# A change to a kernel

A Trainium2 kernel in raw Bass. Each change is traced through the code before it is run; then its result is given, and at the end why.

## The inputs

From the reference program:

~~~python
kernel_name = 'mk_xattn_ffn_d4_seqx_r8_8e31cc'
~~~

The reference program's inputs, by name, type and shape:

~~~text
x: float32 [32, 128, 128]
ctx_2048: float32 [32, 128, 256]
itok_Bx1_68_817: int32 [32, 1]
mask_BxS2_if0: int32 [32, 128]
mask_BxS2_ik0: int32 [32, 128]
mask_BxS2_fk1: float32 [32, 128]
L0_xattn_b: float32 [128]
L0_ffn_w1: float32 [8, 128, 512]
L0_ffn_w2: float32 [8, 512, 128]
L1_xattn_W_in: float32 [128, 128]
L1_xattn_b_in: float32 [128]
L1_xattn_g_res: float32 [128]
L1_xattn_g_init: float32 [256]
L1_ffn_attention_mask: float32 [4, 1, 512, 512]
L1_ffn_position_ids: int32 [4, 512]
L1_ffn_router_w: float32 [128, 1]
L1_ffn_router_b: float32 [1]
L1_ffn_wq: float32 [128, 128]
L1_ffn_wk: float32 [128, 128]
L1_ffn_wv: float32 [128, 128]
L1_ffn_wo: float32 [128, 128]
L1_ffn_w1: float32 [128, 512]
L1_ffn_w2: float32 [512, 128]
L1_ffn_ln1: float32 [128]
L1_ffn_ln2: float32 [128]
L2_xattn_b: float32 [1]
L2_ffn_w1: float32 [512, 128]
L2_ffn_conv_w: float32 [512, 1, 3]
L2_ffn_conv_b: float32 [512]
L2_ffn_w2: float32 [128, 512]
L3_xattn_W_src: float32 [256, 256]
L3_xattn_b_src: float32 [256]
L3_xattn_W_tgt: float32 [128, 128]
L3_xattn_b_tgt: float32 [128]
L3_xattn_W_out: float32 [128, 256]
L3_xattn_b_out: float32 [128]
L3_ffn_norm1_w: float32 [128]
L3_ffn_norm2_w: float32 [128]
L3_ffn_Wq: float32 [128, 128]
L3_ffn_Wdkv: float32 [64, 128]
L3_ffn_Wuk: float32 [128, 64]
L3_ffn_Wuv: float32 [128, 64]
L3_ffn_Wo: float32 [128, 128]
L3_ffn_ln_g: float32 [64]
L3_ffn_ln_b: float32 [64]
L3_ffn_gate_w: float32 [4, 128]
L3_ffn_gate_b: float32 [4]
L3_ffn_W1: float32 [4, 512, 128]
L3_ffn_b1: float32 [4, 512]
L3_ffn_W2: float32 [4, 128, 512]
L3_ffn_b2: float32 [4, 128]
~~~

## The kernel

This version passes the check below. Parts that the changes do not touch are left out, as marked.

~~~python
import itertools
from contextlib import ExitStack
import numpy as np
import concourse.bass as bass
from concourse import mybir
F32 = mybir.dt.float32
BF16 = mybir.dt.bfloat16
I32 = mybir.dt.int32
ALU = mybir.AluOpType
ACT = mybir.ActivationFunctionType
AX = mybir.AxisListType
B, S, D = 32, 128, 128
C = 2 * D
# ... lines 14 to 28 left out
def steps(engine, count, work):
    last = max(lag for lag, _ in work)
    def step(items):
        for lag, stage in work:
            if lag in items:
                stage(*items[lag])
    whole_steps(engine, count, last, step)
# ... lines 36 to 38 left out
def wait_reuse(engine, signal, item, depth, per_item=1):
    if isinstance(item, int) and item < depth:
        return
    semaphore, begun = signal
    engine.wait_ge(semaphore, item * per_item + (begun - (depth - 1) * per_item))
class Link:
    def __init__(self, engine, signal, item, per_item):
        self.engine, self.per_item, self.n = engine, per_item, 0
        self.sem, begun = signal
# ... lines 48 to 71 left out
class Seq:
    def __init__(self, engine, signal, counts):
        self.engine, self.sem, self.counts = engine, signal, counts
# ... lines 75 to 77 left out
    def count(self, instruction):
        self.counts[self.sem] = self.counts.get(self.sem, 0) + 1
# ... lines 80 to 83 left out
def build(nc, t_in, out):
    with ExitStack() as ctx_:
        sems = {}
        def sem(name):
            if name not in sems:
                sems[name] = ctx_.enter_context(nc.semaphore(name))
            return sems[name]
        begun = {}
        def after(name, n=0):
            return sem(name), n + begun.get(name, 0)
# ... lines 94 to 96 left out
        ctx_all = sb("ctx_all", [S, B, C])
        q_all = sb("q_all", [S, B, D])
        kv_all = sb("kv_all", [S, B, C])
        ident = sb("ident", [128, 128])
# ... lines 101 to 112 left out
        ps = ctx_.enter_context(nc.psum_tensor("ps", [128, 8, 512], F32))
# ... lines 114 to 123 left out
        probs = sb("probs", [128, 2, 16 * 128])
# ... lines 125 to 149 left out
        def moments_vector(dve, kind, stats=None, n=B, beside=None):
            c = moments_taken["v"] = moments_taken.get("v", 0) + 1
# ... lines 152 to 163 left out
            if beside == "ctx":
# ... lines 165 to 182 left out
        def table_for(act, function):
            act.wait_ge(sem("ones_set"), 1)
            at = moments_taken["table"] = moments_taken.get("table", -1) + 1
            nc.scalar.activation(table_junk[:, at:at + 1], ones[:, 0:1], function)
        def moments_scalar(act, n=B):
            c = moments_taken["s"] = moments_taken.get("s", 0) + 1
# ... lines 189 to 191 left out
        def norm(dst, b, k=None):
            return nc.vector.tensor_scalar(dst, x_all[:, b, :], mean_all[:, bass.ts(b, 1)], inv_all[:, bass.ts(b, 1)],
# ... lines 194 to 244 left out
        def done(engine, name, item, count, each=1):
# ... lines 246 to 250 left out
        def attention_vector(dve, L, count, heads, normalise, post):
# ... lines 252 to 324 left out
            def add_post(b, k):
                dve.wait_ge(*after("last_turned" if L in LOW else "first_turned", b + 8))
                stream = {"L1": x1_tiles, "L3": x_all, "L4": z_all}[L]
                dst = stream[:, b, :]
                nc.vector.tensor_tensor(dst, dst, product_at(L), ALU.add).then_inc(sem("x_updated"), 1)
# ... lines 330 to 363 left out
        def attention_gpsimd(pool, L, count, heads, raw):
# ... lines 365 to 387 left out
            def copy_v(b, k):
                src = ctx_all[:, b, D:C] if raw else kv_all[:, b, D:C]
# ... lines 390 to 396 left out
            def cut(b, k, u):
                part = probs[:, k % 2, 8 * u * 128:8 * (u + 1) * 128].rearrange("p (h q) -> p h q", h=8)
# ... lines 399 to 409 left out
            steps(pool, count, work)
        def attention_scalar(act, L, count, heads, raw, post):
# ... lines 412 to 432 left out
            def exps(b, k, u):
                done(act, "weighted", b - 2, count)
                bias = bias_col[:, BIASES.index(L), bass.ts(b, 1)] if L in BIASES else 0.0
                if final_jobs(L) == 1:
                    act.wait_ge(*after("scores", b * 2 + 2))
                    pair = 2 * final_pair(b)
                    nc.scalar.activation(probs[:, k % 2, 0:4 * N].rearrange("p (a n) -> p a n", a=2),
                                         ps[:, pair:pair + 2, 0:2 * N], ACT.Exp, bias=bias).then_inc(sem("probs_ready"), 1)
                    return
                if final_jobs(L) == 4:
                    for g in (2 * u, 2 * u + 1):
                        act.wait_ge(*after("scores", b * 4 + (g + 2) % 4 + 1))
                        nc.scalar.activation(probs[:, k % 2, N * g:N * (g + 1)], ps[:, final_bank(L, b, g), 0:N],
# ... lines 446 to 448 left out
                nc.scalar.activation(probs[:, k % 2, 2 * N * u:2 * N * (u + 1)].rearrange("p (a n) -> p a n", a=2),
# ... lines 450 to 454 left out
            def square(b, k):
# ... lines 456 to 458 left out
                nc.scalar.activation(q_all[:, 16 + 2 * (b % 8):18 + 2 * (b % 8), :].rearrange("p a d -> p (a d)"),
                                     ctx_all[:, b, :], ACT.Square, accum_out=ctx_sq[:, b:b + 1]
# ... lines 461 to 480 left out
        def attention_tensor(pe, L, count, heads, mask_parts, mask, post_w):
# ... lines 482 to 486 left out
            def key_rows(b):
                return ctx_all[:, b, 0:D] if raw else qk_tiles[:, b, 128:256] if L == "L1" else kv_all[:, b, 0:D]
# ... lines 489 to 507 left out
            def halves(r_item, s_item, u):
# ... lines 509 to 535 left out
                if r_item is not None:
# ... lines 537 to 557 left out
                    for i in range(per):
                        for g in r_groups:
                            bank, at = raw_at(L, b, g, N)
                            dst = ps[:, bank, at + 128 * i:at + 128 * i + 128]
                            last = nc.tensor.matmul(dst, qTm[rows_of(g), k, 128 * i:128 * i + 128], kT[rows_of(g), k, :],
# ... lines 563 to 565 left out
                if s_item is not None:
                    b, k = s_item
                    for i in range(per):
                        for g in s_groups:
                            bank, at = final_at(L, b, g, N)
                            dst = ps[:, bank, at + 128 * i:at + 128 * i + 128]
                            last = nc.tensor.matmul(dst, sel_max[rows_of(g), i, :], nmT[rows_of(g), k, :], start=False,
# ... lines 573 to 604 left out
            def turns(items):
# ... lines 606 to 629 left out
                def first_part():
# ... lines 631 to 641 left out
                    if post and item(7):
                        b, k = item(7)
                        done(pe, "o_scaled", b, count)
                        last = nc.tensor.transpose(ps[:, 6, 256:384], o_sb[:, k % 2, :], ident[:])
                    if item(1):
# ... lines 647 to 651 left out
                        nc.tensor.transpose(ps[:, 6, 0:128], query_rows(b, k), ident[:])
                        last = nc.tensor.transpose(ps[:, 6, 128:256], key_rows(b), ident[:])
# ... lines 654 to 683 left out
            def weighted(b, k):
# ... lines 685 to 692 left out
                for half in (1, 0):
# ... lines 694 to 698 left out
                    for i in range(deep):
                        for j in range(4):
                            h = half * G + deep * j + i
                            last = nc.tensor.matmul(ps[32 * j:32 * j + 32, 7, 128 * half:128 * half + 128],
                                                    v_tile(k % 2, heads, 4 * half + j, i),
                                                    probs[:, k % 2, 128 * h:128 * h + 128], start=i == 0,
                                                    stop=i == deep - 1)
                last.then_inc(sem("weighted"), 1)
            def step(items):
                second = 5 if BANKS[L] == "items" else 4
                if 2 in items or second in items:
                    halves(items.get(2), items.get(second), 0)
# ... lines 711 to 714 left out
                if 2 in items or 4 in items:
                    halves(items.get(2), items.get(4), 1)
# ... lines 717 to 743 left out
        route_tmp = probs[:, 0, 0:512].rearrange("p (k d) -> p k d", k=RING)
        route_row = probs[0:B, 1, 0:640]
# ... lines 746 to 760 left out
        mg = probs[:, 1, 1536:2048].rearrange("p (t s) -> p t s", t=TILES)
# ... lines 762 to 776 left out
        w_src = sb("w_src", [128, 2, 256])
# ... lines 778 to 793 left out
        z_all = ctx_all[:, 16:32, :].rearrange("p a b -> p (a b)").rearrange("p (b d) -> p b d", b=B)
        inv_ln = ctx_inv
        phase_no = {}
        def phase_end(engine):
            n = phase_no.get(engine, 0) + 1
            phase_no[engine] = n
            engine.drain().then_inc(sem("phase_done"), 1)
            engine.wait_ge(sem("phase_done"), 5 * n)
        def turn_rows(pe):
            def stage(b, k):
                pe.wait_ge(*after("normed", b + 1))
                wait_reuse(pe, after("rowT"), b, 2)
                nc.tensor.transpose(ps[:, k % 2, 0:128], row32[:, k % 2, :], ident[:]).then_inc(sem("turned"), 1)
            return stage
        def turn_x(pe):
            def stage(b, k):
                wait_reuse(pe, after("rowT"), b, 2)
                nc.tensor.transpose(ps[:, k % 2, 0:128], x_all[:, b, :], ident[:]).then_inc(sem("turned"), 1)
            return stage
        def take_rows(act, scale=1.0, dst=None):
            def stage(b, k):
                act.wait_ge(*after("turned", b + 1))
                wait_reuse(act, after("used"), b, 2)
                to = rowT[:, k % 2, :] if dst is None else dst(k)
                nc.scalar.activation(to, ps[:, k % 2, 0:128], ACT.Copy, scale=scale).then_inc(sem("rowT"), 1)
            return stage
# ... lines 820 to 834 left out
        def ffn0_vector(dve):
# ... lines 836 to 839 left out
            steps(dve, B, [(3, add), (4, lambda b, k: measure(dve, after("added"), b))])
# ... lines 841 to 843 left out
        def ffn0_scalar(act):
# ... lines 845 to 850 left out
            steps(act, B, [(1, take_rows(act))])
        def ffn0_tensor(pe):
# ... lines 853 to 862 left out
            steps(pe, B, [(1, turn_x(pe)), (2, multiply)])
# ... lines 864 to 902 left out
        def depool_scalar(act):
# ... lines 904 to 912 left out
            def norm_b(b, k):
# ... lines 914 to 922 left out
            steps(act, B, [(0, spread_lens), (3, norm_b), (4, take_matrix), (4, take_row)])
        def depool_gpsimd(pool):
            def take_patch(b, k):
                wait_reuse(pool, after("used"), b, 2)
                nc.gpsimd.tensor_tensor(patch[:, k % 2, :], ctx_all[:, b, 0:D], g_init[:],
                                        ALU.mult).then_inc(sem("dp_patch"), 1)
            steps(pool, B, [(3, take_patch)])
        def depool_tensor(pe):
# ... lines 931 to 945 left out
            def total(b, k):
# ... lines 947 to 950 left out
                dst = ps[:, 2 + k % 2, 0:128]
                nc.tensor.matmul(dst, rowT[:, k % 2, :], wg[:], start=True, stop=False)
                nc.tensor.matmul(dst, onesb[0:3, :], bias_rows[:, 0:128], start=False, stop=False)
                nc.tensor.matmul(dst, spread[:, k % 2, :], patch[:, k % 2, :], start=False,
                                 stop=True).then_inc(sem("used"), 1)
            def turn(b, k):
                pe.wait_ge(*after("normed", b + 1))
                wait_reuse(pe, after("rowT"), b, 1)
                nc.tensor.transpose(ps[:, 0, 0:128], row32[:, k % 2, :], ident[:]).then_inc(sem("turned"), 1)
            steps(pe, B, [(0, ends), (2, counts), (4, matrix), (4, turn), (5, total)])
        xd_all = q_all
        def route_vector(dve):
# ... lines 963 to 987 left out
            steps(dve, B, [(0, weigh)])
# ... lines 989 to 1008 left out
        def route_scalar(act):
            act.wait_ge(sem("rt_shift"), 1)
            def norm_b(b, k):
                nc.scalar.activation(xd_all[:, b, :], x_all[:, b, :], ACT.Identity, bias=shift_all[:, bass.ts(b, 1)],
                                     scale=inv_all[:, bass.ts(b, 1)]).then_inc(sem("rt_normed"), 1)
            steps(act, B, [(0, norm_b)])
            act.wait_ge(sem("ga_angles"), 1)
            nc.scalar.activation(small[:, 64:96], small[:, 0:32], ACT.Sin).then_inc(sem("ga_sines"), 1)
        def route_tensor(pe):
            pe.wait_ge(sem("rt_wcol"), 1)
            nc.tensor.matmul(ps[0:B, 4, 0:128], wcol[:], ident[:], start=True, stop=True).then_inc(sem("rt_wT"), 1)
            pe.wait_ge(sem("rt_coded"), 1)
            nc.tensor.matmul(ps[:, 5, 0:B], route_row[:, 384:512], ident[0:B, 0:B], start=True, stop=True)
            nc.tensor.matmul(ps[:, 5, B:2 * B], route_row[:, 512:640], ident[0:B, 0:B], start=True,
                             stop=True).then_inc(sem("rt_turned"), 1)
        qD, kvD = q_all, kv_all
        def gather_tensor(pe):
# ... lines 1026 to 1055 left out
            for T in range(TILES):
                last = nc.tensor.transpose(ps[:, 6, 128 * T:128 * T + 128], x1_rows[:, T, :], ident[:])
# ... lines 1058 to 1075 left out
        def gather_vector(dve):
# ... lines 1077 to 1110 left out
            m = probs[:, 0, 0:512].rearrange("p (t s) -> p t s", t=TILES)
# ... lines 1112 to 1118 left out
            for T in range(TILES):
# ... lines 1120 to 1124 left out
                a, c_, d, e = (probs[:, 1, 512 * (T % 2) + 128 * i:512 * (T % 2) + 128 * i + 128].rearrange(
# ... lines 1126 to 1137 left out
        hidden = probs[:, 0, :].rearrange("p (c t) -> p c t", c=4)
        pairT = probs[:, 1, 0:1024].rearrange("p (o t) -> p o t", o=2)
        def expand_tensor(pe):
            for o in range(2):
                for T in range(TILES):
                    pairs = pick_pair[:, o, 4 * T:4 * T + 4, :].rearrange("p h n -> p (h n)")
                    last = nc.tensor.transpose(ps[:, 4 + o, 128 * T:128 * T + 128], pairs, ident[:])
            last.then_inc(sem("ex_pickT"), 1)
            pe.wait_ge(sem("ex_normed"), 1)
            for T in range(TILES):
                last = nc.tensor.transpose(ps[:, 6, 128 * T:128 * T + 128], x1_rows[:, T, :], ident[:])
# ... lines 1149 to 1199 left out
                dve.wait_ge(sem("ex_scattered"), T + 1)
                part = x_all[:, T * PER_TILE:(T + 1) * PER_TILE, :].rearrange("p (j o) d -> p j (o d)", o=2)
                V.tensor_tensor(part, part, ps[:, 4 * (T % 2):4 * (T % 2) + 4, 0:256], ALU.add).then_inc(sem("ex_added"), 1)
                if T:
                    measure_tile(T - 1)
            measure_tile(TILES - 1)
        def bit_vector(dve):
            def norm_b(b, k):
                wait_reuse(dve, after("turned"), b, 2)
                link = Link(dve, after("link"), b, 6)
                m, r = mv[:, k % 2, :], row32[:, k % 2, :]
                yield link.count(norm(r, b))
                yield link.count(nc.vector.tensor_reduce(m[:, 3:4], r, AX.X, ALU.max, apply_absolute_value=True))
                yield link.count(nc.vector.tensor_scalar(m[:, 3:4], m[:, 3:4], 1e-5, 1.0 / 127.0, ALU.max, ALU.mult))
                yield link.count(nc.vector.reciprocal(m[:, 4:5], m[:, 3:4]))
                yield link.count(nc.vector.tensor_scalar(r, r, m[:, 4:5], MAGIC, ALU.mult, ALU.add))
                yield link.count(nc.vector.tensor_scalar(r, r, MAGIC, m[:, 3:4], ALU.subtract, ALU.mult))
                dve.sem_inc(sem("normed"), 1)
                link.end()
            def quantise(b, k):
                dve.wait_ge(sem("bt_silu"), b + 1)
                link = Link(dve, after("link2"), b, 5)
                h, r = probs[:, k % 2, 0:512], rank[:, k % 2, :]
                yield link.count(nc.vector.tensor_reduce(r[:, 0:1], h, AX.X, ALU.max, apply_absolute_value=True))
                yield link.count(nc.vector.tensor_scalar(r[:, 0:1], r[:, 0:1], 1e-5, 1.0 / 127.0, ALU.max, ALU.mult))
                yield link.count(nc.vector.reciprocal(r[:, 1:2], r[:, 0:1]))
                yield link.count(nc.vector.tensor_tensor(scale2[:, k:k + 1], r[:, 0:1], inv_w[:, 3:4], ALU.mult))
                yield link.count(nc.vector.tensor_scalar(h, h, r[:, 1:2], MAGIC, ALU.mult, ALU.add))
                wait_reuse(dve, after("bt_turned2"), b, 2)
                nc.vector.tensor_scalar(q2[:, k % 2, :], h, MAGIC, None, ALU.subtract).then_inc(sem("bt_quantised"), 1)
                link.end()
            def add(b, k):
                dve.wait_ge(sem("bt_out"), b + 1)
                nc.vector.scalar_tensor_tensor(x_all[:, b, :], ps[:, 6 + k % 2, 0:128], scale2[:, k:k + 1],
                                               x_all[:, b, :], ALU.mult, ALU.add).then_inc(sem("added"), 1)
                measure(dve, after("added"), b)
            def take2(b, k):
                dve.wait_ge(sem("bt_turned2"), b + 1)
                wait_reuse(dve, after("bt_out"), b, 2)
                nc.vector.tensor_copy(q2T[:, k % 2, :, :].rearrange("p c t -> p (c t)"),
                                      bank_b[4 + k % 2][:, 0:512]).then_inc(sem("bt_q2T"), 1)
            def step(items):
                in_turns(*([quantise(*items[3])] if 3 in items else []), *([norm_b(*items[0])] if 0 in items else []))
                if 4 in items:
                    take2(*items[4])
                if 5 in items:
                    add(*items[5])
            whole_steps(dve, B, 5, step)
        def bit_scalar(act):
            def silu(b, k):
                act.wait_ge(*after("used", b + 1))
                wait_reuse(act, after("bt_quantised"), b, 2)
                nc.scalar.activation(probs[:, k % 2, 0:512], ps[:, 2 + k % 2, :], ACT.Silu).then_inc(sem("bt_silu"), 1)
            table_for(act, ACT.Silu)
            steps(act, B, [(1, take_rows(act, dst=lambda k: xqT[:, k % 2, 1:129])), (2, silu)])
        def bit_tensor(pe):
            def hidden(b, k):
                pe.wait_ge(*after("rowT", b + 1))
                wait_reuse(pe, after("bt_silu"), b, 2)
                dst = ps[:, 2 + k % 2, :]
                nc.tensor.matmul(dst, onesb[0:3, :], bias_rows[:, 640:1152], start=True, stop=False)
                for tap in range(3):
                    last = nc.tensor.matmul(dst, xqT[:, k % 2, tap:tap + 128], tap_w[:, tap, :],
                                            start=False, stop=tap == 2)
                last.then_inc(sem("used"), 1)
            def turn2(b, k):
                pe.wait_ge(sem("bt_quantised"), b + 1)
                wait_reuse(pe, after("bt_q2T"), b, 2)
                for c in range(4):
                    last = nc.tensor.transpose(bank_b[4 + k % 2][:, 128 * c:128 * c + 128],
                                               q2[:, k % 2, 128 * c:128 * c + 128], identb[:])
                last.then_inc(sem("bt_turned2"), 1)
            def output(b, k):
                pe.wait_ge(sem("bt_q2T"), b + 1)
                wait_reuse(pe, after("added"), b, 2)
                for c in range(4):
                    last = nc.tensor.matmul(ps[:, 6 + k % 2, 0:128], q2T[:, k % 2, c, :], w2_q[:, c, :],
# ... lines 1277 to 1295 stand in the diff
                nc.scalar.activation(q_all[:, b, :], ps[:, 4 + k % 2, 0:128], ACT.Copy,
                                     scale=mask_q[:, bass.ts(b, 1)]).then_inc(sem("cr_q"), 1)
            def take_kv(b, k):
# ... lines 1299 to 1312 stand in the diff
                dst = ps[:, 4 + k % 2, 0:256]
# ... lines 1314 to 1328 stand in the diff
        pair_halves = probs[:, 0, :].rearrange("p (k i n) -> p k i n", k=RING, i=2)
        turned_halves = probs[:, 0, 0:1024].rearrange("p (k n) -> p k n", k=RING)
        PAIRS = B // 2
        def pair_banks(p):
            at = 2 + 2 * (p % 3)
            return ps[:, at:at + 2, :]
        def latent_vector(dve):
            V = nc.vector
            inv_both = inv_all[:, 0:B]
            V.scalar_tensor_tensor(shift_all[:], mean_all[:], -1.0, inv_ln[:], ALU.mult, ALU.mult
                                   ).then_inc(sem("la_shift"), 1)
            def query(b, k):
                dve.wait_ge(*after("used", b + 1))
                wait_reuse(dve, after("la_q"), b, RING)
                src, own = ps[:, 2 + k, :], inv_both[:, b:b + 1]
                half = turned_halves[:, k, :]
                V.scalar_tensor_tensor(half[:, 0:128], src[:, 0:128], own, rope[:, 0, :], ALU.mult, ALU.mult)
                V.scalar_tensor_tensor(half[:, 128:256], src[:, 128:256], own, rope[:, 1, :], ALU.mult, ALU.mult)
                V.bn_stats(lat_stat[:, b, :], src[:, 256:320]).then_inc(sem("la_halves"), 1)
            steps(dve, B, [(3, query)])
            dve.wait_ge(sem("la_halves"), B)
            c = moments_taken["v"] = moments_taken.get("v", 0) + 1
            q = Seq(dve, sem("vector_step"), moments_taken)
            part, var, root, twice, apart = (moment[:, i, 0:B] for i in range(5))
            st = lat_stat
            q.count(V.tensor_tensor(apart, st[:, :, 1], st[:, :, 4], ALU.subtract))
            q.count(V.tensor_tensor(part, st[:, :, 2], st[:, :, 5], ALU.add))
            q(V.tensor_tensor(twice, st[:, :, 1], st[:, :, 4], ALU.add))
            q.count(V.scalar_tensor_tensor(apart, apart, 0.25, apart, ALU.mult, ALU.mult))
            q(V.tensor_tensor(var, inv_both, inv_both, ALU.mult))
            q(V.scalar_tensor_tensor(part, part, 1.0 / LATENT, apart, ALU.mult, ALU.add))
            q(V.tensor_tensor(var, var, part, ALU.mult))
            q(V.tensor_scalar(var, var, 1e-5, None, ALU.add))
            dve.sem_inc(sem("variance"), 1)
            dve.wait_ge(sem("deviation"), c)
            q(V.reciprocal(apart, root))
            q(V.scalar_tensor_tensor(part, apart, -0.5, apart, ALU.mult, ALU.mult))
            q(V.tensor_tensor(part, part, var, ALU.mult))
            q(V.scalar_tensor_tensor(apart, part, 1.5, apart, ALU.add, ALU.mult))
            q(V.tensor_tensor(lat_scale, apart, inv_both, ALU.mult))
            q(V.scalar_tensor_tensor(lat_shift, twice, -0.5, lat_scale, ALU.mult, ALU.mult))
            dve.sem_inc(sem("la_scaled"), 1)
            def key(p, k):
                dve.wait_ge(sem("la_kv"), 2 * p + 2)
                wait_reuse(dve, after("la_k"), p, RING)
                wide = rope[:, 2:4, :].rearrange("p r n -> p (r n)").unsqueeze(1).broadcast_to([128, 2, 256])
                V.tensor_tensor(pair_halves[:, k, :, :], pair_banks(p)[:, :, 0:256], wide, ALU.mult
                                ).then_inc(sem("la_key_halves"), 1)
            dve.wait_ge(sem("la_q"), B)
            steps(dve, PAIRS, [(3, key)])
        def latent_gpsimd(pool):
            pads_gpsimd(pool, 16)
            def query(b, k):
                pool.wait_ge(sem("la_halves"), b + 1)
                half = turned_halves[:, k, :]
                nc.gpsimd.tensor_tensor(q_all[:, b, :], half[:, 0:128], half[:, 128:256],
                                        ALU.add).then_inc(sem("la_q"), 1)
            def key(p, k):
                pool.wait_ge(sem("la_key_halves"), p + 1)
                half = pair_halves[:, k, :, :]
                nc.gpsimd.tensor_tensor(kv_all[:, 2 * p:2 * p + 2, 0:128], half[:, :, 0:128], half[:, :, 128:256],
                                        ALU.add).then_inc(sem("la_k"), 1)
            steps(pool, B, [(4, query)])
            steps(pool, PAIRS, [(4, key)])
        def latent_scalar(act):
            nc.scalar.activation(w_h1[:], w_h1[:], ACT.Copy, scale=col("norm1")).then_inc(sem("la_weights"), 1)
            act.wait_ge(sem("la_centred"), 1)
            nc.scalar.activation(w_h1[:], ps[:, 6, 0:320], ACT.Copy).then_inc(sem("la_weights"), 1)
            act.wait_ge(sem("la_shift"), 1)
            def take_latent(b, k):
                act.wait_ge(sem("la_halves"), b + 1)
                nc.scalar.activation(lat_raw[:, b, :], ps[:, 2 + k, 256:320], ACT.Copy).then_inc(sem("la_raw"), 1)
            def take_z(b, k):
                nc.scalar.activation(z_all[:, b, :], x_all[:, b, :], ACT.Identity, bias=shift_all[:, b:b + 1],
                                     scale=inv_ln[:, b:b + 1]).then_inc(sem("z_set"), 1)
            steps(act, B, [(1, take_rows(act)), (3, take_z), (4, take_latent)])
            moments_scalar(act)
            act.wait_ge(sem("la_scaled"), 1)
# ... lines 1407 to 1423 left out
            steps(act, PAIRS, [(0, scale), (1, take_turned), (3, take_v)])
        def latent_tensor(pe):
            pe.wait_ge(sem("la_weights"), 1)
            nc.tensor.matmul(ps[:, 6, 0:320], centre[:], w_h1[:], start=True, stop=True).then_inc(sem("la_centred"), 1)
            def queries(b, k):
# ... lines 1429 to 1434 left out
            steps(pe, B, [(1, turn_x(pe)), (2, queries)])
            pe.wait_ge(sem("la_raw"), B)
            def turn_latents(p, k):
                pe.wait_ge(sem("la_latent"), 2 * p + 2)
                wait_reuse(pe, after("la_latentT"), p, 2)
                nc.tensor.transpose(ps[:, k % 2, 0:128], o_sb[:, k % 2, :], ident[:]).then_inc(sem("la_latent_turned"), 1)
            def keys(p, k):
# ... lines 1442 to 1447 left out
            steps(pe, PAIRS, [(1, turn_latents), (2, keys)])
        GROUPS = B // 4
        CHUNKS = N_EXP3 * HID // 128
        w_up = ctx_all[:, 0:8, :].rearrange("p a b -> p (a b)").rearrange("p (c h) -> p c h", c=16)
        w_down = ctx_all[:, 8:16, :].rearrange("p a b -> p (a b)").rearrange("p (c h) -> p c h", c=16)
# ... lines 1453 to 1469 left out
        def expert_vector(dve):
# ... lines 1471 to 1502 left out
            def combine(i, k, link, e):
# ... lines 1504 to 1506 left out
                dst = total if e == 0 else term
                link(nc.vector.scalar_tensor_tensor(dst, ps[:, 4 + e % 2, :], b2_col[:, e:e + 1], chosen[:, k, e, :],
# ... lines 1509 to 1559 left out
        def expert_tensor(pe):
            def prepare(i, k):
                pe.wait_ge(sem("mo_normed"), i * 4 + 4)
                for j in range(4):
                    last = nc.tensor.transpose(ps[:, 2, 128 * j:128 * j + 128], xm_rows[:, 128 * j:128 * j + 128],
                                               ident[:])
# ... lines 1566 to 1590 left out
            def turn_back(i):
                pe.wait_ge(sem("mo_total"), i + 1)
                for j in range(4):
                    last = nc.tensor.transpose(ps[:, 7, 128 * j:128 * j + 128], total[:, 128 * j:128 * j + 128],
                                               ident[:])
# ... lines 1596 to 1631 left out
        first_loads = [
            (ident[:], t_in["c_ident"]), (sel_rows[:], t_in["c_sel_rows"]), (iota_p[:], t_in["c_iota_p"]),
            (lens_i[:, 0, :], t_in["itok"].rearrange("b one -> (one b)").partition_broadcast(128)),
# ... lines 1635 to 1637 left out
        loads = [
# ... lines 1639 to 1654 left out
            (w_src[:], t_in["W_srcT"].rearrange("(c f) o -> f c o", f=128)),
# ... lines 1656 to 1674 left out
        def prep_sync(sp):
            n = B // X_PARTS
            for i in range(X_PARTS):
                sp.dma_start(x_all[:, i * n:(i + 1) * n, :], t_in["x"][i * n:(i + 1) * n].rearrange("b s d -> s b d")
                             ).then_inc(sem("x_loaded_%d" % i), 16)
            n = B // CTX_PARTS
            for i in range(CTX_PARTS):
                sp.dma_start(ctx_all[:, i * n:(i + 1) * n, :],
                             t_in["ctx"][i * n:(i + 1) * n].rearrange("b s d -> s b d")
                             ).then_inc(sem("ctx_loaded_%d" % i), 16)
        def late_loads(sp):
            sp.dma_start(kv_all[:, :, 0:128], t_in["f0_w1T"].rearrange("e (c n) h -> n (e c) h", n=128)
                         ).then_inc(sem("l0_weights"), 16)
            sp.dma_start(kv_all[:, :, 128:256], t_in["f0_w2"].rearrange("e (c n) h -> n (e c) h", n=128)
                         ).then_inc(sem("l0_weights"), 16)
            for dst, src in loads:
                sp.dma_start(dst, src, allow_slow_non_contiguous=True).then_inc(sem("small_loaded"), 16)
            sp.wait_ge(sem("l0_weights"), 32)
            sp.wait_ge(sem("small_loaded"), 16 * len(loads))
# ... lines 1694 to 1697 left out
        def prep_scalar(act):
            for dst, src in first_loads:
                act.dma_start(dst, src, allow_slow_non_contiguous=True).then_inc(sem("first_loaded"), 16)
            act.wait_ge(sem("first_loaded"), 16 * len(first_loads))
            A = nc.scalar
            A.activation(identb[:], ident[:], ACT.Copy).then_inc(sem("prep_cast"), 1)
# ... lines 1704 to 1723 left out
        def prep_vector(dve):
# ... lines 1725 to 1732 left out
            q.count(V.tensor_scalar(centre[:], ident[:], 1.0 / D, None, ALU.subtract))
# ... lines 1734 to 1739 left out
                stats(i)
            dve.wait_ge(sem("measured"), B)
        def split_biases(pool):
            q = Seq(pool, sem("aside_seq"), moments_taken)
            pool.wait_ge(sem("small_loaded"), 16 * len(loads))
            for part in range(3):
                q(nc.gpsimd.tensor_copy(bias_parts[:, part, :], bias_cols[:]))
                if part < 2:
                    q(nc.gpsimd.tensor_tensor(bias_cols[:], bias_cols[:], bias_parts[:, part, :], ALU.subtract))
            pool.sem_inc(sem("biases_split"), 1)
        def ffn0_aside(pool):
            q = Seq(pool, sem("aside_seq"), moments_taken)
            V = nc.gpsimd
            q(V.tensor_copy(ik_f[:], lens_i[:, 1, :]))
            pool.sem_inc(sem("valid_ready"), 1)
            q.count(V.tensor_copy(lens_f[:], lens_i[:, 2, :]))
            q.count(V.tensor_copy(pos_f[:], lens_i[:, 3, 0:4]))
            q.count(V.tensor_copy(upperb[:], upper[:]))
            q.count(V.tensor_copy(onesb[:], ones[:]))
            q.count(V.tensor_scalar(wg[:], wg[:], col("g_res"), None, ALU.mult))
            q(V.tensor_scalar(g_init[:], g_init[:], PATCH_GAIN, None, ALU.mult))
        def route_aside(pool):
            q = Seq(pool, sem("aside_seq"), moments_taken)
            V = nc.gpsimd
            bias, valid = small[:, 128:160], small[:, 160:192]
            q.count(V.memset(xqT[:], 0.0))
            q.count(V.tensor_scalar(causal[:], above[:], BIG, None, ALU.mult))
            q(V.tensor_copy(valid, ik_f[:]))
            to_bias(q, V, bias, valid, 1, 1e30, col("L2_b"), any_valid)
            q(V.tensor_scalar(valid, mask_f[:], 0.0, -1.0, ALU.is_equal, ALU.mult))
            q(V.tensor_scalar(valid, valid, 1.0, None, ALU.add))
            to_bias(q, V, bias, valid, 2, 1e30, None, None)
            q(V.tensor_scalar(mask_q[:], mask_f[:], 0.25, None, ALU.mult))
        def round_weights(pool):
            q = Seq(pool, sem("aside_seq"), moments_taken)
            V = nc.gpsimd
            for w, i in ((w1_nat, 0), (w2_nat, 1)):
                q(V.tensor_scalar(w, w, inv_w[:, i:i + 1], MAGIC, ALU.mult, ALU.add))
                q(V.tensor_scalar(w, w, MAGIC, -1.0, ALU.subtract, ALU.max))
            q(V.tensor_scalar(w1_nat, w1_nat, 1.0, inv_w[:, 2:3], ALU.min, ALU.mult))
            q(V.tensor_scalar(w2_q[:].rearrange("p c d -> p (c d)"), w2_nat, 1.0, None, ALU.min))
            for tap in range(3):
                q(V.tensor_tensor(tap_w[:, tap, :], w1_nat, tap_w[:, tap, :], ALU.mult))
        setups = {}
        def pads_gpsimd(pool, heads):
            n = setups["g"] = setups.get("g", 0) + 1
            nc.gpsimd.memset(v_wide[:], 0.0).then_inc(sem("v_cleared"), 1)
            pool.wait_ge(sem("v_cleared"), 3 * n - 2)
            for i in range(2):
                nc.gpsimd.memset(v_blocks(i, heads)[:, :, D // heads:D // heads + 1], 1.0).then_inc(sem("v_cleared"), 1)
            pool.wait_ge(sem("v_cleared"), 3 * n)
        def expert_loads(sp):
            sp.dma_start(w_up.rearrange("p (e c) h -> p e (c h)", e=N_EXP3), t_in["W1T"].rearrange("e d n -> d e n")).then_inc(sem("experts_loaded"), 16)
            sp.dma_start(w_down, t_in["W2T"].rearrange("e (c h) d -> h (e c) d", h=128)).then_inc(sem("experts_loaded"), 16)
            sp.wait_ge(sem("experts_loaded"), 32)
        def store(sp):
            for i in range(GROUPS):
                sp.wait_ge(sem("mo_done"), i + 1)
                sp.dma_start(out[4 * i:4 * i + 4].rearrange("b s d -> s b d"),
                             x_all[:, 4 * i:4 * i + 4, :]).then_inc(sem("stored"), 16)
            sp.wait_ge(sem("stored"), 16 * GROUPS)
        def tile_mask(k, part):
            return mask3[:, k, part, :]
        def causal_mask(g, j):
            return causal[32 * g:32 * g + 32, j, :]
        def clear_choice(dve):
            nc.vector.memset(nm3[:], 0.0).then_inc(sem("choice_cleared"), 1)
            dve.wait_ge(sem("choice_cleared"), 1)
        def row_counts(**more):
            return {n: B * each for n, each in dict(normed=1, turned=1, rowT=1, used=1, **more).items()}
        phases = [
            dict(sync=prep_sync, scalar=prep_scalar, gpsimd=prep_gpsimd, vector=prep_vector),
            dict(vector=lambda e: attention_vector(e, "L0", B, 16, True, False),
                 counts=attention_counts("L0", B, 16, False),
                 gpsimd=lambda e: attention_gpsimd(e, "L0", B, 16, True),
                 scalar=lambda e: attention_scalar(e, "L0", B, 16, True, False),
                 tensor=lambda e: attention_tensor(e, "L0", B, 16, 0, None, None), sync=late_loads),
            dict(vector=ffn0_vector, scalar=ffn0_scalar, tensor=ffn0_tensor, gpsimd=ffn0_aside,
                 counts={n: B for n in ("turned", "rowT", "used", "added")}),
            dict(vector=depool_vector, scalar=depool_scalar, tensor=depool_tensor, gpsimd=depool_gpsimd,
                 counts=row_counts(added=1, link2=2, link3=1)),
            dict(vector=route_vector, scalar=route_scalar, tensor=route_tensor, gpsimd=route_aside),
            dict(vector=gather_vector, scalar=gather_scalar, tensor=gather_tensor),
            dict(vector=lambda e: attention_vector(e, "L1", TILES, 16, False, True),
                 counts=attention_counts("L1", TILES, 16, True),
                 gpsimd=lambda e: (attention_gpsimd(e, "L1", TILES, 16, False), round_weights(e)),
                 scalar=lambda e: attention_scalar(e, "L1", TILES, 16, False, True),
                 tensor=lambda e: attention_tensor(e, "L1", TILES, 16, 3, tile_mask, w_o1[:])),
            dict(vector=expand_vector, scalar=expand_scalar, tensor=expand_tensor, gpsimd=lambda e: pads_gpsimd(e, 8)),
            dict(vector=lambda e: attention_vector(e, "L2", B, 8, True, False),
                 counts=attention_counts("L2", B, 8, False),
# ... lines 1831 to 1837 stand in the diff
            dict(vector=lambda e: attention_vector(e, "L3", B, 8, False, True),
                 counts=attention_counts("L3", B, 8, True),
                 gpsimd=lambda e: attention_gpsimd(e, "L3", B, 8, False),
                 scalar=lambda e: attention_scalar(e, "L3", B, 8, False, True),
                 tensor=lambda e: attention_tensor(e, "L3", B, 8, 0, None, w_out2[:])),
            dict(vector=lambda e: latent_vector(e), tensor=latent_tensor,
                 scalar=latent_scalar, gpsimd=latent_gpsimd,
                 counts={n: B for n in ("turned", "rowT", "used")}),
            dict(vector=lambda e: attention_vector(e, "L4", B, 16, False, True),
                 counts=attention_counts("L4", B, 16, True),
                 gpsimd=lambda e: attention_gpsimd(e, "L4", B, 16, False),
                 scalar=lambda e: attention_scalar(e, "L4", B, 16, False, True),
                 tensor=lambda e: attention_tensor(e, "L4", B, 16, 1, causal_mask, w_o3[:]),
                 sync=expert_loads),
            dict(vector=lambda e: (clear_choice(e), expert_vector(e)), scalar=expert_scalar, tensor=expert_tensor, gpsimd=expert_gpsimd,
                 sync=store),
        ]
        def with_moments(kind, phase, beside=None):
            v, a, wide = phase["vector"], phase["scalar"], B if beside is None else 2 * B
            return dict(phase, vector=lambda e: (moments_vector(e, kind, beside=beside), v(e)),
                        scalar=lambda e: (moments_scalar(e, wide), a(e)))
        for at, kind, beside in ((1, "ln", None), (2, "ln", None), (3, "ln_rms", "ctx"), (4, "ln", None),
                                 (8, "ln", None), (9, "ln", None), (10, "ln", None), (12, "ln_rms6", "ln"),
                                 (14, "rms", None)):
            phases[at] = with_moments(kind, phases[at], beside)
        def run(engine, name):
            begun.clear()
            for phase in phases:
                if name in phase:
                    phase[name](engine)
                phase_end(engine)
                for n, count in phase.get("counts", {}).items():
                    begun[n] = begun.get(n, 0) + count
        block = ctx_.enter_context(nc.Block())
        @block.sync
        def _(sp):
            run(sp, "sync")
        @block.scalar
        def _(act):
            run(act, "scalar")
        @block.gpsimd
        def _(pool):
            run(pool, "gpsimd")
        @block.vector
        def _(dve):
            run(dve, "vector")
        @block.tensor
        def _(pe):
            run(pe, "tensor")
def constants():
    t = np.arange(128)
    a = np.exp(np.float64(np.log(-np.expm1(-0.001))))
    power = t[:, None] - t[None, :]
    f32 = np.float32
    inv = 1.0 / 10000.0 ** (np.arange(4) / 4)
    ang = np.arange(S)[:, None].astype(f32) * inv.astype(f32)[None, :]
    cos, sin = np.cos(ang.astype(np.float64)), np.sin(ang.astype(np.float64))
    cos_q = np.tile(np.concatenate([cos, cos], 1), (1, 16))
    sin_q = np.tile(np.concatenate([-sin, sin], 1), (1, 16))
    s = 8 ** -0.5
    slot = np.arange(128) % SLOTS
    batch = np.arange(128) // SLOTS
    up, none = np.arange(1, SLOTS + 1), np.full(SLOTS, -1)
    sel = np.zeros((128, 16))
    for i in range(16):
        sel[3 * i:3 * i + 3, i] = sel[64 + 3 * i:64 + 3 * i + 3, i] = 1
    row = t % 32
    sel_rows = np.stack([row // 2 == i for i in range(4)] + [(row >= 8) & (row < 11)], 1)
    hmask = np.stack([row // 8 == i for i in range(4)] + [row // 16 == i for i in range(2)], 1)
    pv_pick = np.zeros((128, 2, 72))
    for j in range(4):
        for n in range(18):
            pv_pick[32 * j + n, 0, 18 * j + n] = 1
        for n in range(17):
            pv_pick[32 * j + n, 1, 17 * j + n] = 1
    return {
        "c_pv_pick": pv_pick.astype(f32),
        "c_ident": np.eye(128, dtype=f32),
        "c_upper": (t[:, None] <= t[None, :]).astype(f32),
        "c_above": (t[None, None, :] > 32 * np.arange(4)[None, :, None] + t[:, None, None] % 32).astype(f32),
        "c_toep": np.where(power >= 0, a ** np.maximum(power, 0), 0).astype(f32),
        "c_iota_p": np.stack([t, t + 1, t - 127], 1).astype(f32),
        "c_iota_pair": np.tile(np.concatenate([up, none, none, up]), (128, 1)).astype(f32),
        "c_sel": sel.astype(f32),
        "c_sel_rows": sel_rows.astype(f32),
        "c_hmask": hmask.astype(f32),
        "c_rope": np.stack([cos_q, sin_q, cos_q * s, sin_q * s], 1).astype(f32),
        "c_outside": np.where((batch[:, None] == batch[None, :]) & (slot[None, :] < KEPT), 0, BIG).astype(f32),
        "c_own": (batch[:, None] == np.arange(PER_TILE)[None, :]).astype(f32),
        "c_freq": np.tile(inv.astype(f32), (128, 1)),
        "c_first": np.tile(np.arange(N_EXP3, 0, -1), (128, 1)).astype(f32),
    }
def kernel(**inputs):
    import concourse.bacc as bacc
    from concourse.bass_utils import run_bass_kernel_spmd
    get = {k: np.asarray(v) for k, v in inputs.items()}
    T = lambda a, *p: np.ascontiguousarray(np.transpose(a, p or None))
# ... lines 1935 to 1941 stand in the diff
        "g_init": get["L1_xattn_g_init"], "amask": get["L1_ffn_attention_mask"],
        "posT": T(get["L1_ffn_position_ids"]), "router_w": get["L1_ffn_router_w"],
        "router_b": get["L1_ffn_router_b"], "wq": get["L1_ffn_wq"], "wk": get["L1_ffn_wk"],
        "wv": get["L1_ffn_wv"], "wo": get["L1_ffn_wo"], "w1": get["L1_ffn_w1"], "w2": get["L1_ffn_w2"],
        "ln1": get["L1_ffn_ln1"], "ln2": get["L1_ffn_ln2"], "L2_b": get["L2_xattn_b"],
        "b_w1T": T(get["L2_ffn_w1"]), "conv_wT": T(get["L2_ffn_conv_w"][:, 0, :]), "conv_b": get["L2_ffn_conv_b"],
        "b_w2T": T(get["L2_ffn_w2"]), "W_srcT": T(get["L3_xattn_W_src"]), "b_src": get["L3_xattn_b_src"],
        "W_tgtT": T(get["L3_xattn_W_tgt"]), "b_tgt": get["L3_xattn_b_tgt"], "W_outT": T(get["L3_xattn_W_out"]),
        "b_out": get["L3_xattn_b_out"], "norm1": get["L3_ffn_norm1_w"], "norm2": get["L3_ffn_norm2_w"],
        "WqT": wqT, "WqT_turned": np.ascontiguousarray(wqT[:, turned]), "WdkvT": T(get["L3_ffn_Wdkv"]),
        "WukT": wukT, "WukT_turned": np.ascontiguousarray(wukT[:, turned]), "WuvT": T(get["L3_ffn_Wuv"]),
        "WoT": T(get["L3_ffn_Wo"]), "ln_g": get["L3_ffn_ln_g"], "ln_b": get["L3_ffn_ln_b"],
        "gateT": T(get["L3_ffn_gate_w"]), "gate_b": get["L3_ffn_gate_b"],
        "W1T": T(get["L3_ffn_W1"], 0, 2, 1), "W2T": T(get["L3_ffn_W2"], 0, 2, 1),
        "b1T": T(get["L3_ffn_b1"].reshape(16, 128)), "b2T": T(get["L3_ffn_b2"]),
    }
    arrays.update(constants())
    nc = bacc.Bacc("TRN2", target_bir_lowering=False, num_devices=1)
    t_in = {n: nc.dram_tensor("in_" + n, a.shape, mybir.dt.from_np(a.dtype), kind="ExternalInput").ap()
            for n, a in arrays.items()}
    out = nc.dram_tensor("out_0", (B, S, D), F32, kind="ExternalOutput").ap()
    build(nc, t_in, out)
    got = run_bass_kernel_spmd(nc, [{"in_" + n: a for n, a in arrays.items()}], core_ids=[0])
    return got.results[0]["out_0"]
~~~

## The check

Each version is built for the chip and then run in the instruction-level simulator with its race detector on. The run must end, and the outputs must be finite and agree with the reference within bounds. A version can fail by a data race, a semaphore race, a deadlock, NaN or inf, wrong values, a read of memory that it has not written, or a refusal by the build. The simulator fills memory that was never written with NaN and refuses most reads of bytes that still belong to an earlier tile. The race detector takes semaphore waits and drains, with what follows from them, as order. Queue order serves between TensorE's matmuls and transposes, except in the row-tile case below; on another engine it does not order a compute instruction's write after an earlier compute instruction's read, whatever the distance. It also counts as data races, when nothing orders them, two engines on one PSUM bank and 32-partition quadrant, reads included; two matmuls from different row tiles of one tiling mode into one bank and quadrant; and two Pool instructions in which different Q7 cores both read or both write the same 16 partitions, the cores being counted from each operand's start partition. A wait on an engine's compute instruction covers its earlier compute instructions. Most reads of SBUF or PSUM bytes last written under another tensor's name are refused, padding included.

## Change 1, to the kernel above

~~~diff
--- before.py
+++ after.py
@@ -1277,19 +1277,19 @@
                                             start=c == 0, stop=c == 3)
                 last.then_inc(sem("bt_out"), 1)
             steps(pe, B, [(4, turn2), (5, output), (1, turn_rows(pe)), (2, hidden)])
+        ctxT = ctx_all[:].rearrange("p a b -> p (a b)").rearrange("p (c b s) -> p c b s", c=2, b=B)
+        def context_by_feature(sp):
+            for c in range(2):
+                sp.dma_start(ctxT[:, c, :, :], t_in["ctxT"][128 * c:128 * c + 128]).then_inc(sem("ctxT_loaded"), 16)
         def cross_vector(dve):
             def norm_b(b, k):
                 wait_reuse(dve, after("turned"), b, 2)
                 norm(row32[:, k % 2, :], b).then_inc(sem("normed"), 1)
-            def take_ctx(b, k):
-                dve.wait_ge(sem("cr_ctx_turned"), b + 1)
-                wait_reuse(dve, after("cr_kv"), b, 2)
-                nc.vector.tensor_copy(probs[:, k % 2, 0:256], ps[:, 2 + k % 2, 0:256]).then_inc(sem("cr_ctxT"), 1)
             def add(b, k):
                 dve.wait_ge(*after("used", b + 1))
                 nc.vector.tensor_tensor(x_all[:, b, :], x_all[:, b, :], ps[:, 4 + k % 2, 128:256],
                                         ALU.add).then_inc(sem("added"), 1)
-            steps(dve, B, [(0, norm_b), (1, take_ctx), (3, add)])
+            steps(dve, B, [(0, norm_b), (3, add)])
         def cross_scalar(act):
             def take_q(b, k):
                 act.wait_ge(*after("added", b + 1))
@@ -1299,14 +1299,8 @@
                 act.wait_ge(sem("cr_kv"), b + 1)
                 nc.scalar.activation(kv_all[:, b, :], ps[:, 6 + k % 2, 0:256], ACT.Copy,
                                      scale=mask_f[:, bass.ts(b, 1)]).then_inc(sem("cr_kv_taken"), 1)
-            steps(act, B, [(1, take_rows(act)), (3, take_kv), (3, take_q)])
+            steps(act, B, [(1, take_rows(act)), (2, take_kv), (3, take_q)])
         def cross_tensor(pe):
-            def turn_ctx(b, k):
-                wait_reuse(pe, after("cr_ctxT"), b, 2)
-                for c in range(2):
-                    last = nc.tensor.transpose(ps[:, 2 + k % 2, 128 * c:128 * c + 128],
-                                               ctx_all[:, b, 128 * c:128 * c + 128], ident[:])
-                last.then_inc(sem("cr_ctx_turned"), 1)
             def queries(b, k):
                 pe.wait_ge(*after("rowT", b + 1))
                 wait_reuse(pe, after("cr_q"), b, 2)
@@ -1314,15 +1308,16 @@
                 nc.tensor.matmul(dst, onesb[0:3, :], bias_rows[:, 384:640], start=True, stop=False)
                 nc.tensor.matmul(dst, rowT[:, k % 2, :], w_tgt[:], start=False, stop=True).then_inc(sem("used"), 1)
             def keys(b, k):
-                pe.wait_ge(sem("cr_ctxT"), b + 1)
+                if b == 0:
+                    pe.wait_ge(sem("ctxT_loaded"), 32)
                 wait_reuse(pe, after("cr_kv_taken"), b, 2)
                 dst = ps[:, 6 + k % 2, 0:256]
                 nc.tensor.matmul(dst, onesb[0:3, :], bias_rows[:, 128:384], start=True, stop=False)
                 for c in range(2):
-                    last = nc.tensor.matmul(dst, probs[:, k % 2, 128 * c:128 * c + 128], w_src[:, c, :],
+                    last = nc.tensor.matmul(dst, ctxT[:, c, b, :], w_src[:, c, :],
                                             start=False, stop=c == 1)
                 last.then_inc(sem("cr_kv"), 1)
-            steps(pe, B, [(1, turn_rows(pe)), (1, turn_ctx), (2, queries), (2, keys)])
+            steps(pe, B, [(1, turn_rows(pe)), (1, keys), (2, queries)])
         lat_raw = ctx_all[:, 0:8, :].rearrange("p a b -> p (a b)").rearrange("p (b n) -> p b n", b=B)
         lat_stat = ctx_all[:, 8, 0:6 * B].rearrange("p (b n) -> p b n", b=B)
         lat_scale, lat_shift = ctx_all[:, 9, 0:B], ctx_all[:, 9, B:2 * B]
@@ -1831,7 +1826,7 @@
                  gpsimd=lambda e: attention_gpsimd(e, "L2", B, 8, True),
                  scalar=lambda e: attention_scalar(e, "L2", B, 8, True, False),
                  tensor=lambda e: attention_tensor(e, "L2", B, 8, 0, None, None)),
-            dict(vector=bit_vector, scalar=bit_scalar, tensor=bit_tensor,
+            dict(vector=bit_vector, scalar=bit_scalar, tensor=bit_tensor, sync=context_by_feature,
                  counts=row_counts(added=1, link=6, link2=5)),
             dict(vector=cross_vector, scalar=cross_scalar, tensor=cross_tensor,
                  counts=row_counts(added=1)),
@@ -1935,7 +1930,7 @@
     turned = np.arange(128).reshape(16, 2, 4)[:, ::-1, :].reshape(-1)
     wqT, wukT = T(get["L3_ffn_Wq"]), T(get["L3_ffn_Wuk"])
     arrays = {
-        "x": get["x"], "ctx": get["ctx_2048"], "itok": get["itok_Bx1_68_817"],
+        "x": get["x"], "ctx": get["ctx_2048"], "ctxT": T(get["ctx_2048"], 2, 0, 1), "itok": get["itok_Bx1_68_817"],
         "if0T": T(get["mask_BxS2_if0"]), "ik0T": T(get["mask_BxS2_ik0"]), "fk1T": T(get["mask_BxS2_fk1"]),
         "L0_b": get["L0_xattn_b"], "f0_w1T": T(get["L0_ffn_w1"], 0, 2, 1), "f0_w2": get["L0_ffn_w2"],
         "w_inT": T(get["L1_xattn_W_in"]), "b_in": get["L1_xattn_b_in"], "g_res": get["L1_xattn_g_res"],
~~~

### Trace

1. The hunks in order.
- Cross section: new view `ctxT` of `ctx_all`, new function `context_by_feature` with two DMAs and semaphore `ctxT_loaded`. `take_ctx` leaves the Vector queue, and with it `cr_ctxT`, the write of `probs[:, k % 2, 0:256]` and the read of PSUM banks 2 and 3.
- `cross_scalar`: `take_kv` moves from lag 3 to lag 2.
- `cross_tensor`: `turn_ctx` is removed. `keys` waits for `ctxT_loaded` >= 32 at b == 0, reads `ctxT[:, c, b, :]`, and moves from lag 2 to lag 1, ahead of `queries`.
- Phase list: phase 9 (bit) gains `sync=context_by_feature`.
- Host: `arrays` gains `ctxT`, a transposed copy of `ctx_2048`.

2. Shapes. `ctx_all` is [128, 32, 256], so a row has 8192 elements. The split `(c b s)` with c=2 and b=32 gives s = 8192/64 = 128. The host array is `T(ctx, 2, 0, 1)`, from [32, 128, 256] to [256, 32, 128]. Slice c=0 is rows 0:128 and c=1 is rows 128:256, each [128, 32, 128], equal to `ctxT[:, c, :, :]`. Each partition takes 4096 contiguous floats, 16 KiB per half. The last dimension is contiguous on both sides, no cast is asked for, and the partition stays in dim 0. The halves fill elements 0..4095 and 4096..8191 and do not overlap. No SBUF is added.

3. Values. The old operand was the transpose of `ctx_all[:, b, 128c:128c+128]`, so partition f held ctx[b, s, 128c+f] at column s. The new `ctxT[f, c, b, s]` is `t_in["ctxT"][128c+f, b, s]`, the same number. `w_src[:, c, :]` is loaded with `"(c f) o -> f c o"`, so the contraction over f matches in both chunks. The destination is still [128 s, 256]. Did an earlier phase alter the context in place, so that DRAM and SBUF differ? The printed accesses before phase 10 (`key_rows`, `copy_v`, `square`, `take_patch`) only read `ctx_all`. Some lines there are left out, and no printed line writes it after `prep_sync`.

4. Does the DMA overwrite context that is still wanted? It issues in phase 9. L2 in phase 8 reads `ctx_all` on TensorE (`key_rows`) and on Pool (`copy_v` with raw). Every engine ends phase 8 with `engine.drain().then_inc(sem("phase_done"), 1)` and waits for `5 * n`. No engine can add its next increment before that wait, so the sync queue issues only after all five drains. The reads are ordered before the write.

5. Does phase 9 touch `ctx_all`? `bit_vector`, `bit_scalar` and `bit_tensor` name `row32`, `mv`, `probs`, `rank`, `scale2`, `inv_w`, `q2`, `q2T`, `xqT`, `tap_w`, `w2_q`, `onesb`, `bias_rows`, `identb`, `x_all` and PSUM, besides what their helpers name. Could one of these be a view of `ctx_all`? In the passing code `turn_ctx` read the whole raw context in phase 10. A write through such a view in phase 9 would have spoiled it, and a value kept there from earlier would have spoiled L2 as well. Phase 9's moments have `beside=None`, while the `"ctx"` branch belongs to phase 3. The views `z_all`, `lat_raw`, `w_up` and `w_down` are used from phase 12 on. This closes.

6. DMA completion. Phase 9's end drains the sync engine but does not prove that data landed. The only phase-10 readers are the `keys` matmuls. Two DMAs add 16 each, so the full total is 32. The Trainium skill (DMA: Bandwidth & Descriptors) warns that two in-flight DMAs on one semaphore make a partial count ambiguous. Here the only wait is for the whole 32, which needs both full increments. `keys(0)` waits before any read, and keys 1 to 31 follow on the same queue behind that wait. The phase-12 writers of `ctx_all` come after PE's drains and so inherit the DMA's completion.

7. Removed waits on Vector. `take_ctx` waited on `cr_ctx_turned` and `cr_kv`. `norm_b(b)` writes `row32[:, k % 2]` after `turned` >= b-1, which covers transpose b-2. `add(b)` overwrites `x_all[:, b]` that `norm_b(b)` read, and Vector queue order does not serve for that. The chain normed b+1, `turn_rows(b)`, turned, `take_rows(b)`, rowT, `queries(b)`, used b+1 ends in `add(b)`'s own wait, so the write is ordered without the removed waits.

8. PSUM banks. Transposes use banks 0/1, queries 4/5, keys 6/7.
- `keys(0)` and `keys(1)` write banks 6 and 7 freely; the bit phase's reads of them were drained. `keys(2)` waits `cr_kv_taken` >= 1, `keys(15)` >= 14, `keys(31)` >= 30. In each case item b-2, the last in that bank, has been read.
- `take_kv(b)` waits `cr_kv` >= b+1, posted by the last matmul of the group.
- `queries(b)` waits `cr_q` >= b-1. `take_q(b-2)` itself waited `added` >= b-1, so both readers of bank 4 + b%2 are finished.
- `take_q(b)` and `add(b)` share a bank but are ordered by `added`.
- `turn_rows(b)` waits rowT >= b-1, so the read of its bank is over.
Each key group opens with `start=True` in its own bank; no other group is open there.

9. Does the new schedule deadlock? PE tick t: turn_rows(t-1), keys(t-1), queries(t-2). Scalar tick t: take_rows(t-1), take_kv(t-2), take_q(t-3). Vector tick t: norm(t), add(t-3).
- Tick 1: norm(0) has run, PE turns row 0, waits for the load and does keys(0); Scalar takes row 0.
- Tick 2: turn_rows(1), keys(1), queries(0) with rowT >= 1; Scalar then take_kv(0) with cr_kv >= 1.
- Tick 3: turn_rows(2) needs rowT >= 1; keys(2) needs take_kv(0), Scalar tick 2, which needs keys(0) and turned >= 2, both earlier on PE. queries(1) needs rowT >= 2.
- Middle, b=15: keys(15) at tick 16 needs take_kv(13) at Scalar tick 15. Before it stand take_rows(14) (turned 15, PE tick 15) and take_q(11) at tick 14 (add(11), Vector tick 14, queries(11), PE tick 13). queries(15) at tick 17 needs take_rows(15) (turned at PE tick 16) and take_q(13) at Scalar tick 16, which needs add(13) and queries(13) at PE tick 15. All point backwards.
- Last: keys(31) at tick 32 needs take_kv(29); queries(31) at tick 33 needs rowT 32 and take_q(29); take_kv(31), take_q(31) and add(31) drain afterwards with no PE wait on them. No cycle.

10. Is anything orphaned? `cr_ctx_turned` and `cr_ctxT` lose both their increments and their printed waits. `row_counts(added=1)` names neither. `probs` is no longer written in phase 10 and no remaining cross stage reads it. `with_moments` copies the dict with `dict(phase, ...)`, so phase 9 keeps `sync`, and `run` calls it with `sp`.

11. Operand legality: `ctxT[:, c, b, :]` is 128 partitions by 128 contiguous elements in SBUF, in place of a `probs` slice of the same shape. The moving operand `w_src[:, c, :]` is unchanged. The bytes were written under the name `ctx_all`, which is also the name under the view.

12. Weighing. No fault is found. The riskiest access is the DMA overwriting `ctx_all` a phase early and its read in `keys`; `engine.wait_ge(sem("phase_done"), 5 * n)` orders the start and `pe.wait_ge(sem("ctxT_loaded"), 32)` the end. What remains is a hidden reader of `ctx_all` in omitted lines. The forecast is a pass.

Verdict before the run: it passes the check (chance of passing: 92 in 100).

### Result

The version passed the check. It also gave the right result on a Trainium2 chip.

## Why change 1 passed

A near version failed with a data race:

~~~text
RaceCondition: Single-core race (core 0)
READ(ctx_all) without proper synchronization with prior op WRITE(ctx_all) that updates ctxT_loaded to 16, but this READ only waited on ctxT_loaded >= 0. The prior op is SDMA packets on HWDGE queue of SP (qSPDynamicHW) engines 0,1,2,3,4,5,6,7,8,9,10,11,12,13,14,15 (#70 on engine 0).
Prior Instruction I-133 :  SP DMACopy wait:S[phase_done]>=20 out=[dt.float32@ctx_all_set:[[8192, 128], [1, 4096]]] in=[dt.float32@in_ctxT_set:[[4096, 128], [1, 4096]]] queue=qSPDynamicHW mode=Copy oob_is_err=True cce_op=AluOpType.bypass single_packet=False ant_dge_precooked=True  update:S[ctxT_loaded]+=16
[cut]
~~~

From that version to this one:

~~~diff
--- before.py
+++ after.py
@@ -1814,6 +1814,5 @@
             dict(vector=depool_vector, scalar=depool_scalar, tensor=depool_tensor, gpsimd=depool_gpsimd,
                  counts=row_counts(added=1, link2=2, link3=1)),
-            dict(vector=route_vector, scalar=route_scalar, tensor=route_tensor, gpsimd=route_aside,
-                 sync=context_by_feature),
+            dict(vector=route_vector, scalar=route_scalar, tensor=route_tensor, gpsimd=route_aside),
             dict(vector=gather_vector, scalar=gather_scalar, tensor=gather_tensor),
             dict(vector=lambda e: attention_vector(e, "L1", TILES, 16, False, True),
@@ -1828,5 +1827,5 @@
                  scalar=lambda e: attention_scalar(e, "L2", B, 8, True, False),
                  tensor=lambda e: attention_tensor(e, "L2", B, 8, 0, None, None)),
-            dict(vector=bit_vector, scalar=bit_scalar, tensor=bit_tensor,
+            dict(vector=bit_vector, scalar=bit_scalar, tensor=bit_tensor, sync=context_by_feature,
                  counts=row_counts(added=1, link=6, link2=5)),
             dict(vector=cross_vector, scalar=cross_scalar, tensor=cross_tensor,
~~~

The change could most easily have broken in L2. That phase reads `ctx_all` in its original layout, through `key_rows` on TensorE and `copy_v` on Pool, while `context_by_feature` overwrites the same bytes. Here `sync=context_by_feature` stands in the bit phase. Before it, the sync queue has passed `engine.wait_ge(sem("phase_done"), 5 * n)` with n = 9, so at least 45, after every engine's drain at L2's end. The later side is held by `pe.wait_ge(sem("ctxT_loaded"), 32)` before the first `keys` matmul, the full total of two DMAs of 16.

The near version issued the DMAs in the route phase; its message shows `wait:S[phase_done]>=20`, four ended phases. The blamed READ of `ctx_all` had waited only for `ctxT_loaded >= 0`. The cut message does not name the reader; it is likely L2's, the next printed use of the raw context. The phase barriers in between do not help: they drain the engines, while the data's arrival is told only by `ctxT_loaded`. A wait before L2 would still leave the feature layout where L2 expects the original one (not run).

The deciding rule, that a DMA's data has landed only once its full completion count is reached, is the Trainium skill's (DMA: Bandwidth & Descriptors), and the message applies it.

The trace in hindsight. Step 4 decided it, with step 6: drains at L2's end come before the DMA, and the wait for 32 comes before `keys`. The recounted waits of step 8 (1, 14 and 30 for items 2, 15 and 31) and the ticks of step 9 agree with the code. Step 9 leaves out `take_rows`'s wait on `used`, which also points backwards: `take_rows(14)` needs `queries(12)`, TensorE tick 14. Steps 3 and 5 rested partly on left-out lines and on inference from the earlier kernel; the pass settles for the simulator that no hidden access to `ctx_all` conflicts, and the chip run also gave the right result.

To carry over. When a DMA prefetch on the sync queue overwrites a resident buffer in a new layout, find the last reader of the old layout and place the issue after it, then have the first new reader wait for the DMAs' full total (or the sync queue before its phase ends, as `expert_loads` does), since a phase barrier that drains the engines does not by itself show that the data of such a DMA landed.
